# Schedule of the mask row-max pieces and the diagonal build on the vector engine within each chunk's step loop

A Trainium2 kernel in raw Bass, reviewed for correctness before it was run.

## The reference

~~~python
import numpy as np
import jax
import jax.numpy as jnp
def _softmax(x, axis=-1):
    return jax.nn.softmax(x, axis=axis)
def _gelu(x):
    return jax.nn.gelu(x, approximate=True)
def _silu(x):
    return jax.nn.silu(x)
def _sigmoid(x):
    return jax.nn.sigmoid(x)
def _layernorm(x, axis=-1, eps=1e-05):
    m = jnp.mean(x, axis=axis, keepdims=True)
    v = jnp.var(x, axis=axis, keepdims=True)
    return (x - m) / jnp.sqrt(v + eps)
def _scatter_add(tgt, idx, src, axis=0):
    return tgt.at[idx].add(src)
def _segment_sum(src, seg, n):
    return jax.ops.segment_sum(src, seg, n)
kernel_name = 'mk_adj_resnorm_d2_adj_r2_ad8b26'
def setup_inputs(seed: int=0):
    np.random.seed(seed)
    _w = jnp.asarray
    def _rec_inputs():
        import jax
        import jax.numpy as jnp
        _gk = jax.random.key(seed)
        x = -9.806e-05 + 1 * jax.random.normal(jax.random.fold_in(_gk, 1), (4096, 64), jnp.float32)
        _a = jax.random.bernoulli(jax.random.fold_in(_gk, 2), 0.000976562, (4096, 4096))
        _a = jnp.logical_or(_a, jnp.swapaxes(_a, -1, -2))
        _a = jnp.logical_or(_a, jnp.eye(4096, dtype=bool))
        adj = _a.astype(jnp.int32)
        return (x, adj)
    x, adj = _rec_inputs()
    def _L0_gnn_setup():
        import jax, jax.numpy as jnp
        import numpy as np
        ALPHA = 0.2
        NEG_BIG = -9000000000000000.0
        key = jax.random.key(seed)
        k1, k2, k3, k4, k5 = jax.random.split(key, 5)
        N, M, F_in, F_out = (4096, 4096, 64, 64)
        item_embs = jax.random.normal(k1, (N, F_in), dtype=jnp.float32)
        entity_embs = jax.random.normal(k2, (M, F_in), dtype=jnp.float32)
        adj = jax.random.randint(k3, (N, M), 0, 2, dtype=jnp.int32)
        W = jax.random.normal(k4, (F_in, F_out), dtype=jnp.float32)
        a = jax.random.normal(k5, (2 * F_out, 1), dtype=jnp.float32)
        return {'item_embs': item_embs, 'entity_embs': entity_embs, 'adj': adj, 'W': W, 'a': a}
    _L0_gnn_all = _L0_gnn_setup()
    _L0_gnn_in = {k: v for k, v in _L0_gnn_all.items() if k in ('entity_embs', 'W', 'a')}
    del _L0_gnn_all
    def _L1_gnn_setup():
        import jax, jax.numpy as jnp
        import numpy as np
        N = 6144
        IN_C = 64
        OUT_C = 64
        NEG_INF = -1000000000.0
        key = jax.random.key(seed)
        k1, k2, k3, k4 = jax.random.split(key, 4)
        x = jax.random.normal(k1, (N, IN_C), dtype=jnp.float32)
        edge_index = jax.random.randint(k2, (N, N), 0, 2, dtype=jnp.int32)
        weight_w = jax.random.normal(k3, (IN_C, OUT_C), dtype=jnp.float32) * (1.0 / np.sqrt(IN_C))
        weight_a = jax.random.normal(k4, (2 * OUT_C, 1), dtype=jnp.float32) * (1.0 / np.sqrt(OUT_C))
        bias = jnp.zeros((OUT_C,), dtype=jnp.float32)
        return {'x': x, 'edge_index': edge_index, 'weight_w': weight_w, 'weight_a': weight_a, 'bias': bias}
    _L1_gnn_all = _L1_gnn_setup()
    _L1_gnn_in = {k: v for k, v in _L1_gnn_all.items() if k in ('weight_w', 'weight_a', 'bias')}
    del _L1_gnn_all
    return {'x': x, 'adj': adj, 'L0_gnn_entity_embs': _L0_gnn_in['entity_embs'], 'L0_gnn_W': _L0_gnn_in['W'], 'L0_gnn_a': _L0_gnn_in['a'], 'L1_gnn_weight_w': _L1_gnn_in['weight_w'], 'L1_gnn_weight_a': _L1_gnn_in['weight_a'], 'L1_gnn_bias': _L1_gnn_in['bias']}
def reference(x, adj, L0_gnn_entity_embs, L0_gnn_W, L0_gnn_a, L1_gnn_weight_w, L1_gnn_weight_a, L1_gnn_bias):
    import jax
    import jax.numpy as jnp
    def _L0_gnn_ref(item_embs, entity_embs, adj, W, a):
        import jax, jax.numpy as jnp
        import numpy as np
        ALPHA = 0.2
        NEG_BIG = -9000000000000000.0
        F_out = W.shape[1]
        Wh = item_embs @ W
        We = entity_embs @ W
        a1 = a[:F_out, 0]
        a2 = a[F_out:, 0]
        scores = (Wh @ a1)[:, None] + (We @ a2)[None, :]
        e = jnp.where(scores > 0, scores, ALPHA * scores)
        e = jnp.where(adj > 0, e, NEG_BIG)
        attention = jax.nn.softmax(e, axis=1)
        entity_emb_weighted = attention @ entity_embs
        h_prime = entity_emb_weighted + item_embs
        return jax.nn.elu(h_prime)
    def _L1_gnn_ref(x, edge_index, weight_w, weight_a, bias):
        import jax, jax.numpy as jnp
        import numpy as np
        N = 6144
        IN_C = 64
        OUT_C = 64
        NEG_INF = -1000000000.0
        wh = x @ weight_w
        a_src = weight_a[:OUT_C, 0]
        a_dst = weight_a[OUT_C:, 0]
        e = (wh @ a_src)[:, None] + (wh @ a_dst)[None, :]
        e = jax.nn.leaky_relu(e, negative_slope=0.01)
        scores = jnp.where(edge_index > 0, e, NEG_INF)
        attention = jax.nn.softmax(scores, axis=1)
        out = attention @ wh
        return out + bias
    x = _layernorm(x + _L0_gnn_ref(x, L0_gnn_entity_embs, adj, L0_gnn_W, L0_gnn_a), axis=-1)
    x = _layernorm(x + _L1_gnn_ref(x, adj, L1_gnn_weight_w, L1_gnn_weight_a, L1_gnn_bias), axis=-1)
    return x
_drawn_inputs = setup_inputs
def setup_inputs(seed=0):
    import zlib
    import numpy as np
    out = dict(_drawn_inputs(seed))
    spreads = {'L1_gnn_bias': (0.0, 0.1)}
    factors = {}
    for name, (base, spread) in spreads.items():
        noise = np.random.default_rng([zlib.crc32(name.encode()), seed]).standard_normal(out[name].shape)
        drawn = base * np.exp(spread * noise) if base else spread * noise
        out[name] = jnp.asarray(drawn.astype(out[name].dtype))
    for name, factor in factors.items():
        out[name] = (out[name] * factor).astype(out[name].dtype)
    return out
~~~

## The kernel before

This version passed the check below.

Parts that the change does not touch are left out, as marked.

~~~python
from contextlib import ExitStack
import concourse.bass as bass
from concourse import mybir
F32 = mybir.dt.float32
BF16 = mybir.dt.bfloat16
FP8 = mybir.dt.float8e4
I8 = mybir.dt.int8
I32 = mybir.dt.int32
ALU = mybir.AluOpType
ACT = mybir.ActivationFunctionType
AX = mybir.AxisListType
P = 128
ALPHAS = (0.2, 0.01)
LN_EPS = 1e-5
ONE_AS_INT8, HALF_AS_INT8 = 56.0, 48.0
MASK_MARGIN = 60.0
WIDTHS = ((4, 8, 8, 8, 4), (2, 6, 8, 8, 6, 2))
SEEDS = ((20, 26, 26, 12, 0), (26, 22, 18, 10, 0, 0))
def build(nc, x, adj, E, W0, a0, W1, a1, bias, out):
    N, F = x.shape
    F1 = F + 1
    G = 32
    JT = N // P
    chunks = [(l, sum(w[:c]), w[c]) for l, w in enumerate(WIDTHS) for c in range(len(w))]
    NCH = len(chunks)
    NC = len(WIDTHS[0])
    assert all(sum(w) == JT for w in WIDTHS)
    RT = max(max(w) for w in WIDTHS)
    CW = RT * P
    HALF = N // 2
    Q = 4
    QW = N // Q
    BY_ACT = WIDTHS[0][0] + WIDTHS[0][1]
    AHEAD = 2 * (WIDTHS[0][0] + 2)
    EARLY_J = 10
    LAG = 2
    SETUP_AT = 5
    GT = 4
    PB = 3
    ZB = 3
    BANK = 512
    FIRSTS = (0, NC)
    LASTS = (NC - 1, NCH - 1)
    u_scr = nc.dram_tensor("u_row_scratch", [N], BF16, kind="Internal").ap()
    s_scr = nc.dram_tensor("S_rows_scratch", [2, N], F32, kind="Internal").ap()
    with ExitStack() as ctx:
        def sb(name, shape, dt=F32):
            return ctx.enter_context(nc.sbuf_tensor(name, shape, dt))
        def sem(name):
            return ctx.enter_context(nc.semaphore(name))
# ... lines 51 to 56 left out
        VE = sb("VE", [P, JT, F])
        X = sb("X", [P, JT, F])
        junk = sb("junk", [P, 2, 5 * N // 16], I8)
        D = sb("D", [P, 2, RT, P], BF16)
# ... lines 61 to 91 left out
        ext = sb("ext", [P, 3])
        g3 = sb("g3", [P, 3])
        uoff = sb("uoff", [P, 2])
        tmin, halfR, Alo1, Alo2, Alo, K = (sb(n, [P, 1]) for n in ("tmin", "halfR", "Alo1", "Alo2", "Alo", "K"))
        tanh_bias = sb("tanh_bias", [P, 1])
        acol = sb("acol", [F, 4])
        prod = Pm[:, 0:2, :].rearrange("p a b -> p (a b)").rearrange("p (n f) -> p n f", f=F)
        xprod = S_row[:, :, :].rearrange("p a b -> p (a b)").rearrange("p (n f) -> p n f", f=F)
        arep = tB[0:F, :, :].rearrange("p a b -> p (a b)").rearrange("p (k m) -> p k m", m=P)
        wraw = o[0:F, 0:2, 0:F]
        wT = tA[0:F, 0:2, 0:F]
        wabs = tA[:, 2, 0:F]
        colsum = tA[:, 7, 0:F]
        totrep = tAB[0:F, 0:P]
        zps = ctx.enter_context(nc.psum_tensor("zps", [P, ZB, CW], F32))
        acc = ctx.enter_context(nc.psum_tensor("acc", [P, 2, BANK], F32))
        w_loaded, b_loaded, e_loaded, x_loaded = sem("w_loaded"), sem("b_loaded"), sem("e_loaded"), sem("x_loaded")
        adj_landed = [sem("adj_landed0"), sem("adj_landed1")]
        S_landed = [sem("S_landed0"), sem("S_landed1")]
        u_landed = [sem(f"u_landed{c}") for c in range(NC)]
        scr_written, out_written = sem("scr_written"), sem("out_written")
        memsets, ident_done, identb_done = sem("memsets"), sem("ident_done"), sem("identb_done")
        arep_done, wT_turned, wT_saved = sem("arep_done"), sem("wT_turned"), sem("wT_saved")
        wbc_done, wbc_saved, pick_done = sem("wbc_done"), sem("wbc_saved"), sem("pick_done")
        W1d_loaded = sem("W1d_loaded")
        S_first_written = sem("S_first_written")
        S_first_landed = [sem("S_first_landed0"), sem("S_first_landed1")]
        xprod_done, udiag_done, uspread_done, u_saved = (
            sem(n) for n in ("xprod_done", "udiag_done", "uspread_done", "u_saved"))
        ext_done, g3_done, ebias_done = sem("ext_done"), sem("g3_done"), sem("ebias_done")
        uS_ready, uS_turned, rows_saved = sem("uS_ready"), sem("uS_turned"), sem("rows_saved")
        colsum_done, tot_done, totrep_saved = sem("colsum_done"), sem("tot_done"), sem("totrep_saved")
        totW_done, totW_saved = sem("totW_done"), sem("totW_saved")
        tanh_done, compared, max_done, D_ready = sem("tanh_done"), sem("compared"), sem("max_done"), sem("D_ready")
        turned, z_done, exp_done, pv_done = sem("turned"), sem("z_done"), sem("exp_done"), sem("pv_done")
        seed_done = sem("seed_done")
        acc_saved, proj_done, o_saved = sem("acc_saved"), sem("proj_done"), sem("o_saved")
        flag_added, rden_done, min_done, elu_done = sem("flag_added"), sem("rden_done"), sem("min_done"), sem("elu_done")
        y_done, tot1_done, sq_done, tot2_done = sem("y_done"), sem("tot1_done"), sem("sq_done"), sem("tot2_done")
        rstd_done, new_done = sem("rstd_done"), sem("new_done")
        sprod_done, tprod_done = sem("sprod_done"), sem("tprod_done")
        dve_chain, pool_chain = sem("dve_chain"), sem("pool_chain")
        block = ctx.enter_context(nc.Block())
        def layer(C):
            return chunks[C][0]
        def R(C):
            return chunks[C][2]
        def xcols(C):
            return slice(chunks[C][1], chunks[C][1] + chunks[C][2])
        def rows(C):
            return slice(chunks[C][1] * P, (chunks[C][1] + chunks[C][2]) * P)
        def written(event):
            return 32 * min(event, NC - 1) + 16 * (event == NC)
        def early(q):
            n = chunks[NC - 1][1]
            if q == Q - 1:
                return slice(n * P, N)
            return slice(q * n // (Q - 1) * P, (q + 1) * n // (Q - 1) * P)
        def u_of(q):
            return [c for c in range(NC) if early(q).start < rows(c).stop and rows(c).start < early(q).stop]
        users = []
        for C in range(NCH):
            for J in range(JT):
                if C in FIRSTS:
                    users += [("totals", layer(C))] * (J == 2) + [("totals W", layer(C))] * (J == 5)
                else:
                    users += [("sums", C - 1)] * (J == 4) + [("rows", C - 1)] * (J == 22 and layer(C) == 0)
                users += [("step", JT * C + J)]
            if C in LASTS:
                users += [("sums", C)]
                if layer(C) == 0:
                    users += [("u", C), ("rows", C)]
        place = {user: n for n, user in enumerate(users)}
        def buf(what, number):
            return place[what, number] % ZB
        def wait_buf(eng, what, number):
            n = place[what, number]
            if n >= ZB:
                what, number = users[n - ZB]
                eng.wait_ge({"step": exp_done, "sums": o_saved, "rows": rows_saved, "totals": totrep_saved,
                             "totals W": totW_saved, "u": u_saved}[what],
                            {"rows": number + 2, "u": JT // GT + 1}.get(what, number + 1))
        seeded_steps = set()
        for C in range(NCH):
            may = [k for k in range(JT * C, JT * (C + 1)) if place["step", k] >= ZB
                   and users[place["step", k] - ZB][0] == "step" and users[place["step", k] - ZB][1] >= JT * C]
            n = SEEDS[layer(C)][C - FIRSTS[layer(C)]]
            seeded_steps |= {k for i, k in enumerate(may) if (i + 1) * n // len(may) > i * n // len(may)}
        def seeded(k):
            return k in seeded_steps
        def seeds(k):
            return sum(seeded(i) for i in range(k))
        def wait_v(eng, H):
            if H < 2 * BY_ACT:
                eng.wait_ge(tanh_done, H + 1)
            else:
                eng.wait_ge(compared, H + 1 - 2 * BY_ACT)
        def wait_S(eng, C):
            if C < 2:
                eng.wait_ge(S_first_landed[C], 16)
            else:
                eng.wait_ge(S_landed[C % 2], 16 * (C // 2))
        def group_tiles(C):
            return 2 if R(C) > 4 else 1
        def pieces_before(C):
            return Q * sum(R(c) for c in range(C))
        def u_bank(g):
            z = g // 2 % 2 if g < JT // GT else buf("u", NC - 1)
            return zps[:, z, g % 2 * BANK:(g % 2 + 1) * BANK]
        def udiag(g):
            return D[:, g // 2 % 2, g % 2 * GT:(g % 2 + 1) * GT, :]
        def stored(C):
            return 16 * (C - NC + 1)
        def halves_at(C, J):
            if C + 1 >= NC:
                return []
            first, end = max(AHEAD, 2 * chunks[C + 1][1]), 2 * (chunks[C + 1][1] + R(C + 1))
            return [h for h in range(first, end) if (h - first) * 27 // (end - first) == J]
        def pieces_at(C, J):
            if C + 1 == NC:
                n = (Q - 2) * R(NC)
                return [(i, i % R(NC), i // R(NC)) for i in range(n) if EARLY_J + i * (JT - EARLY_J) // n == J]
            if C + 1 == NCH:
                return []
            n = Q * R(C + 1)
            return [(i, i // Q, i % Q) for i in range(n) if i * 28 // n + 1 == J]
        def chain(eng, sem_, count):
            def link(ins):
                count[0] += 1
                ins.then_inc(sem_, 1)
                eng.wait_ge(sem_, count[0])
            return link
        @block.sync
        def _(sp):
            def load_half(H):
                if H >= 2:
                    wait_v(sp, H - 2)
                sp.dma_start(adj_in[:, H % 2, :], adj[H // 2 * P:(H // 2 + 1) * P, H % 2 * HALF:(H % 2 + 1) * HALF])\
                    .then_inc(adj_landed[H % 2], 16)
            def load_S(C):
                if C >= 2:
                    sp.wait_ge(z_done, JT * (C - 1) - seeds(JT * (C - 1)))
                    sp.wait_ge(seed_done, seeds(JT * (C - 1)))
                sp.dma_start(S_row[:, C % 2, 0:R(C) * P], s_scr[layer(C):layer(C) + 1, rows(C)]
                             .broadcast_to([P, R(C) * P])).then_inc(S_landed[C % 2], 16)
            def store_rows(C):
                sp.wait_ge(rows_saved, C + 2)
                if C < NC - 1:
                    sp.dma_start(u_scr[rows(C)].rearrange("(n m) -> n m", m=P), rowsU[0:R(C), :])\
                        .then_inc(scr_written, 16)
                sp.dma_start(s_scr[1, rows(C)].rearrange("(n m) -> n m", m=P), rowsS[0:R(C), :])\
                    .then_inc(scr_written, 16)
            def load_u(C):
                sp.dma_start(u_row[:, rows(C)], u_scr[rows(C)].rearrange("(one n) -> one n", one=1)
                             .broadcast_to([P, R(C) * P])).then_inc(u_landed[C], 16)
            def store_out(C):
                sp.wait_ge(new_done, C + 1)
                sp.dma_start(out[rows(C), :].rearrange("(r p) f -> p r f", p=P), tB[:, 0:R(C), :])\
                    .then_inc(out_written, 16)
            sp.dma_start(wraw[:, 0, :], W0).then_inc(w_loaded, 16)
            for k in range(2):
                sp.dma_start(acol[:, k:k + 1], a0[k * F:(k + 1) * F, :]).then_inc(w_loaded, 16)
            sp.dma_start(VE[:, :, :], E.rearrange("(n p) f -> p n f", p=P)).then_inc(e_loaded, 16)
            for H in range(AHEAD):
                load_half(H)
            for C in range(NCH):
                for J in range(JT):
                    for H in halves_at(C, J):
                        load_half(H)
                if C == NC - 1:
                    sp.wait_ge(max_done, pieces_before(NC))
                    sp.wait_ge(scr_written, written(NC - 2))
                    for c in range(NC - 2):
                        load_u(c)
                    load_S(NC)
                    store_rows(NC - 2)
                    sp.wait_ge(scr_written, written(NC - 1))
                    load_u(NC - 2)
                    store_rows(NC - 1)
                    sp.wait_ge(scr_written, written(NC))
                    load_S(NC + 1)
                elif 1 <= C < NC:
                    store_rows(C - 1)
                    load_S(C + 1)
                elif NC < C < NCH - 1:
                    load_S(C + 1)
                if C > NC:
                    store_out(C - 1)
            store_out(NCH - 1)
            sp.wait_ge(out_written, stored(NCH - 1))
        def epilogue(eng, ns, link, C, sums=None, squares=None, inverse=None, scores=None):
            n = R(C)
            b3 = [P, n, F]
            xs = X[:, xcols(C), :]
            h, tAf, tBf = o[:, 0:n, 0:F], tA[:, 0:n, 0:F], tB[:, 0:n, :]
            def per_row(t):
                return t.unsqueeze(2).broadcast_to(b3)
            def per_feature(t):
                return t.unsqueeze(1).broadcast_to(b3)
            eng.wait_ge(totW_saved, layer(C) + 1)
            eng.wait_ge(proj_done, C + 1)
            eng.wait_ge(D_ready, C + 1)
            link(ns.tensor_tensor(tA[:, 0:n, :], flag[:, C % 2, 0:n].unsqueeze(2).broadcast_to([P, n, F1]),
                                  totW[:, :].unsqueeze(1).broadcast_to([P, n, F1]), ALU.mult))
            eng.wait_ge(o_saved, C + 1)
            ns.tensor_tensor(o[:, 0:n, :], o[:, 0:n, :], tA[:, 0:n, :], ALU.add).then_inc(flag_added, 1)
            if C in LASTS:
                reciprocal(C)
            eng.wait_ge(rden_done, C + 1)
            link(ns.tensor_tensor(h, h, per_row(rden[:, 0:n]), ALU.mult))
            if C == 0:
                eng.wait_ge(x_loaded, 16)
            link(ns.tensor_tensor(tBf, h, xs, ALU.add))
            if layer(C) == 0:
                ns.tensor_scalar(tAf, tBf, 0.0, -3.0e38, ALU.min, ALU.max).then_inc(min_done, 1)
                eng.wait_ge(min_done, C + 1)
                link(ns.tensor_tensor(tBf, tBf, tAf, ALU.subtract))
                link(ns.tensor_tensor(tBf, tBf, xs, ALU.add))
                eng.wait_ge(elu_done, C + 1)
                link(ns.tensor_scalar(h, h, 1.0, -1.0, ALU.mult, ALU.add))
                ns.tensor_tensor(tBf, tBf, h, ALU.add).then_inc(y_done, 1)
            else:
                if C == NC:
                    eng.wait_ge(b_loaded, 16)
                ns.tensor_tensor(tBf, tBf, per_feature(bias_bc[:, :]), ALU.add).then_inc(y_done, 1)
            if C in LASTS:
                sums(C)
            eng.wait_ge(tot1_done, C + 1)
            link(ns.tensor_scalar(mean[:, 0:n], tot1[:, 0:n], -1.0 / F, 0.0, ALU.mult, ALU.add))
            link(ns.tensor_tensor(tBf, tBf, per_row(mean[:, 0:n]), ALU.add))
            ns.tensor_tensor(tAf, tBf, tBf, ALU.mult).then_inc(sq_done, 1)
            (squares if C in LASTS else inverse)(C)
            eng.wait_ge(rstd_done, C + 1)
            ns.tensor_tensor(xs if layer(C) == 0 else tBf, tBf, per_row(rstd[:, 0:n]), ALU.mult).then_inc(new_done, 1)
            if layer(C) == 0:
                eng.wait_ge(new_done, C + 1)
                ns.tensor_tensor(tAf, xs, per_feature(wbc[:, 2, :]), ALU.mult).then_inc(sprod_done, 1)
                ns.tensor_tensor(tBf, xs, per_feature(wbc[:, 3, :]), ALU.mult).then_inc(tprod_done, 1)
                if C in LASTS:
                    scores(C)
        def reciprocal(C):
            nc.vector.wait_ge(flag_added, C + 1)
            nc.vector.reciprocal(rden[:, 0:R(C)], o[:, 0:R(C), F]).then_inc(rden_done, 1)
        @block.gpsimd
        def _(pool):
            link = chain(pool, pool_chain, [0])
            g = nc.gpsimd
            g.memset(identf[:, :], 0.0).then_inc(ident_done, 1)
            g.memset(W1d[:, :], 0.0).then_inc(memsets, 1)
            g.memset(totW[:, F:F1], float(N)).then_inc(memsets, 1)
            g.memset(ones[:, :], 1.0).then_inc(memsets, 1)
# ... lines 343 to 368 left out
            pool.wait_ge(memsets, 5)
            for C in range(NCH):
                if C in LASTS:
                    inverse(C)
# ... lines 373 to 377 left out
        def _(act):
# ... lines 379 to 447 left out
            for H in range(SETUP_AT, AHEAD):
                convert(H)
            for C in range(NCH):
                act.wait_ge(ebias_done, 3 * (layer(C) + 1))
                wait_S(act, C)
                for J in range(JT):
                    k = JT * C + J
                    if C not in FIRSTS:
                        if J == 2:
                            save_acc(C - 1)
                        if J == 5:
                            save_o(C - 1)
                        if J == 10 and layer(C) == 0:
                            elu_exp(C - 1)
                        if J == 23 and layer(C) == 0:
                            save_rows(C - 1)
                    elif J == 3:
# ... lines 465 to 467 left out
                    for H in halves_at(C, J):
                        if H < 2 * BY_ACT:
                            convert(H)
                    if J + 1 < JT and seeded(k + 1):
                        wait_buf(act, "step", k + 1)
                        a.activation(zps[:, buf("step", k + 1), 0:R(C) * P], S_row[:, C % 2, 0:R(C) * P], ACT.Relu,
# ... lines 474 to 492 left out
        def _(dve):
# ... lines 494 to 522 left out
                if l == 0:
                    d.tensor_scalar(uS[:, 1, :], s_col[:, :], -(1.0 - al), None, ALU.mult).then_inc(uS_ready, 1)
                link(d.tensor_scalar(S_col[:, :], s_col[:, :], -(1.0 - al), None, ALU.mult))
                link(d.tensor_scalar(tau_col[:, :], t_col[:, :], 1.0 - al, None, ALU.mult))
                dve.wait_ge(g3_done, l + 1)
                link(d.tensor_scalar(tmin[:, :], g3[:, 1:2], -1.0, None, ALU.mult))
                if l == 0:
                    link(d.tensor_scalar(uoff[:, 0:1], g3[:, 1:2], 1.0, None, ALU.add))
                link(d.tensor_tensor(halfR[:, :], g3[:, 0:1], g3[:, 1:2], ALU.add))
                link(d.tensor_scalar(halfR[:, :], halfR[:, :], 0.5, MASK_MARGIN, ALU.mult, ALU.add))
                link(d.tensor_scalar(Alo1[:, :], g3[:, 2:3], -(1.0 - al), None, ALU.mult))
                link(d.scalar_tensor_tensor(Alo2[:, :], g3[:, 0:1], -al, Alo1[:, :], ALU.mult, ALU.add))
                link(d.scalar_tensor_tensor(Alo[:, :], g3[:, 0:1], -1.0, Alo2[:, :], ALU.mult, ALU.min))
                link(d.tensor_tensor(K[:, :], Alo[:, :], halfR[:, :], ALU.subtract))
                if l:
                    dve.wait_ge(exp_done, JT * NC)
                d.tensor_scalar(ntau_col[:, :], t_col[:, :], al - 1.0, None, ALU.mult).then_inc(ebias_done, 1)
                d.tensor_scalar(ebias[:, 0, :], t_col[:, :], al, K[:, 0:1], ALU.mult, ALU.add).then_inc(ebias_done, 1)
                d.tensor_scalar(ebias[:, 1, :], t_col[:, :], K[:, 0:1], None, ALU.add).then_inc(ebias_done, 1)
            def column_totals(l):
                V = (VE, X)[l]
                d.tensor_reduce(colsum, V[:, :, :].rearrange("p n f -> p f n"), AX.X, ALU.add).then_inc(colsum_done, 1)
            def compare(H):
                dve.wait_ge(adj_landed[H % 2], 16 * (H // 2 + 1))
                d.tensor_scalar(v[:, H // 2, H % 2 * HALF:(H % 2 + 1) * HALF], adj_in[:, H % 2, :], 0.0, 0.5,
                                ALU.is_gt, ALU.subtract, saturate=False).then_inc(compared, 1)
            def row_max(C, n, r, q):
                at = pieces_before(C) + n
                rt = chunks[C][1] + r
                cols = slice(q * QW, (q + 1) * QW)
                if layer(C) == 0:
                    wait_v(dve, 2 * rt + q // 2)
                if C == 0:
                    dve.wait_ge(u_saved, (q + 1) * QW // (GT * P))
                if C == NC:
                    cols = early(q)
                    for c in u_of(q):
                        if c < NC - 1:
                            dve.wait_ge(u_landed[c], 16)
                        else:
                            dve.wait_ge(u_saved, JT // GT + 1)
                if at >= 2:
                    dve.wait_ge(max_done, at - 1)
                d.tensor_tensor_reduce(out=junk[:, at % 2, 0:cols.stop - cols.start],
                                       in0=v_bytes[:, rt, cols], in1=u_row[:, cols], scale=1.0, scalar=-3.0e38,
                                       op0=ALU.mult, op1=ALU.max, accum_out=um[:, r, q:q + 1]).then_inc(max_done, 1)
            def diagonals(C):
                l, xc = layer(C), xcols(C)
                al = ALPHAS[l]
                n = R(C)
                um8_, T_, a_, A_, g_ = (b[:, 0:n] for b in (um8, T8, a8, A8, g8))
                dve.wait_ge(max_done, pieces_before(C + 1))
                link(d.tensor_reduce(um8_, um[:, 0:n, :], AX.X, ALU.max))
                link(d.tensor_tensor(T_, um8_, u_unit[:, xc], ALU.mult))
                link(d.tensor_scalar(T_, T_, uoff[:, l:l + 1], tmin[:, 0:1], ALU.subtract, ALU.max))
                link(d.scalar_tensor_tensor(a_, T_, -al, S_col[:, xc], ALU.mult, ALU.subtract))
                link(d.scalar_tensor_tensor(A_, T_, -1.0, a_, ALU.mult, ALU.min))
                link(d.scalar_tensor_tensor(g_, A_, K[:, 0:1], g_unit[:, xc], ALU.subtract, ALU.mult))
                if C >= 2:
                    dve.wait_ge(flag_added, C - 1)
                    dve.wait_ge(turned, JT * (C - 1))
                link(d.tensor_scalar(flag[:, C % 2, 0:n], um8_, 0.0, 1.0, ALU.is_lt, ALU.mult))
                for r in range(n):
                    last = d.tensor_scalar(D[:, C % 2, r, :], identb[:, :], g8[:, r:r + 1], None, ALU.mult)
                last.then_inc(D_ready, 1)
            def spread_u(g, u, n):
                if g >= GT:
                    dve.wait_ge(uspread_done, g - GT + 1)
                d.tensor_tensor(udiag(g)[:, 0:n, :], identb[:, :].unsqueeze(1).broadcast_to([P, n, P]),
                                u.unsqueeze(2).broadcast_to([P, n, P]), ALU.mult).then_inc(udiag_done, 1)
            def sums(C):
                dve.wait_ge(y_done, C + 1)
                d.tensor_reduce(tot1[:, 0:R(C)], tB[:, 0:R(C), :], AX.X, ALU.add).then_inc(tot1_done, 1)
            def squares(C):
                dve.wait_ge(sq_done, C + 1)
                d.tensor_reduce(tot2[:, 0:R(C)], tA[:, 0:R(C), 0:F], AX.X, ALU.add).then_inc(tot2_done, 1)
            def scores(C):
                xc = xcols(C)
                dve.wait_ge(sprod_done, C + 1)
                link(d.tensor_reduce(s_col[:, xc], tA[:, 0:R(C), 0:F], AX.X, ALU.add))
                dve.wait_ge(tprod_done, C + 1)
                link(d.tensor_reduce(t_col[:, xc], tB[:, 0:R(C), :], AX.X, ALU.add))
                dve.wait_ge(uS_turned, C + 1)
                d.tensor_scalar(uS[:, 0, 0:R(C)], t_col[:, xc], uoff[:, 1:2], None, ALU.add)
                d.tensor_scalar(uS[:, 1, 0:R(C)], s_col[:, xc], -(1.0 - ALPHAS[1]), None, ALU.mult)\
                    .then_inc(uS_ready, 1)
            scalars(0)
            link(d.tensor_scalar(uS[:, 0, :], t_col[:, :], uoff[:, 0:1], None, ALU.add))
            for g in range(JT // GT):
                spread_u(g, uS[:, 0, g * GT:(g + 1) * GT], GT)
            dve.wait_ge(uS_turned, 1)
            d.tensor_copy(rowsS[:, :], acc[0:JT, 1, 0:P]).then_inc(rows_saved, 1)
            link(d.scalar_tensor_tensor(wabs, wbc[:, 3, :], -1.0, wbc[:, 3, :], ALU.mult, ALU.max))
            link(d.tensor_reduce(uoff[:, 1:2], wabs, AX.X, ALU.add))
            link(d.tensor_scalar(uoff[:, 1:2], uoff[:, 1:2], float(F) ** 0.5, 1.0, ALU.mult, ALU.add))
            dve.wait_ge(memsets, 9)
            for n in range(Q * R(0)):
                row_max(0, n, n // Q, n % Q)
            diagonals(0)
            for C in range(NCH):
                wait_S(dve, C)
                nxt = C + 1
                for J in range(JT):
                    k = JT * C + J
                    if C not in FIRSTS:
                        if J == 7:
                            reciprocal(C - 1)
                        if J == 13:
                            sums(C - 1)
                        if J == 17:
                            squares(C - 1)
                        if J == 21 and layer(C) == 0:
                            scores(C - 1)
                    if not seeded(k):
                        dve.wait_ge(turned, k + 1)
                        z = zps[:, buf("step", k), 0:R(C) * P]
                        d.scalar_tensor_tensor(z, S_row[:, C % 2, 0:R(C) * P], tau_col[:, J:J + 1], z,
                                               ALU.max, ALU.add).then_inc(z_done, 1)
                    if J == 1 and C in FIRSTS:
                        column_totals(layer(C))
                    for H in halves_at(C, J):
                        if H >= 2 * BY_ACT:
                            compare(H)
                    for n, r, q in pieces_at(C, J):
                        row_max(nxt, n, r, q)
                    if J == JT - 2 and nxt < NCH and nxt != NC:
                        diagonals(nxt)
                if C == NC - 1:
                    for n in range((Q - 2) * R(NC), (Q - 1) * R(NC)):
                        row_max(NC, n, n % R(NC), n // R(NC))
                    epilogue(dve, d, link, C, sums, squares, None, scores)
                    dve.wait_ge(uS_ready, NC + 1)
                    spread_u(JT // GT, uS[:, 0, 0:R(C)], R(C))
                    scalars(1)
                    for n in range((Q - 1) * R(NC), Q * R(NC)):
                        row_max(NC, n, n % R(NC), n // R(NC))
                    diagonals(NC)
                if C == NCH - 1:
                    epilogue(dve, d, link, C, sums, squares)
        @block.tensor
        def _(pe):
            t = nc.tensor
            pe.wait_ge(w_loaded, 96)
            pe.wait_ge(ident_done, 2)
            for l in range(2):
                last = t.transpose(zps[0:F, l, 0:F], wraw[:, l, :], identf[0:F, 0:F])
            last.then_inc(wT_turned, 1)
            pe.wait_ge(arep_done, 4)
            pe.wait_ge(wT_saved, 1)
            for k in range(4):
                last = t.matmul(zps[:, 1, BANK + k * F:BANK + (k + 1) * F], arep[:, k, :], wT[:, k // 2, :],
                                start=True, stop=True)
            last.then_inc(wbc_done, 1)
            def turn_rows(C):
                pe.wait_ge(uS_ready, C + 2)
                wait_buf(pe, "rows", C)
                z, n = buf("rows", C), R(C)
                if C < NC - 1:
                    t.transpose(zps[0:n, z, 0:P], uS[:, 0, 0:n], identf[:, :])
                t.transpose(zps[0:n, z, BANK:BANK + P], uS[:, 1, 0:n], identf[:, :]).then_inc(uS_turned, 1)
            def spread_u(g, n):
                pe.wait_ge(udiag_done, g + 1)
                if g == JT // GT:
                    wait_buf(pe, "u", NC - 1)
                elif g >= GT:
                    pe.wait_ge(u_saved, g - GT + 1)
                t.matmul(u_bank(g)[:, 0:n * P], onesb[:, :], udiag(g)[:, 0:n, :].rearrange("p n m -> p (n m)"),
                         start=True, stop=True).then_inc(uspread_done, 1)
            def totals(l):
                pe.wait_ge(colsum_done, l + 1)
                wait_buf(pe, "totals", l)
                t.matmul(zps[0:F, buf("totals", l), 0:1], colsum, ones[:, 0:1], start=True, stop=True)\
                    .then_inc(tot_done, 1)
            def totals_W(l):
                pe.wait_ge(totrep_saved, l + 1)
                wait_buf(pe, "totals W", l)
                t.matmul(zps[:, buf("totals W", l), 0:F], totrep, (identf, W1d)[l][0:F, 0:F],
                         start=True, stop=True).then_inc(totW_done, 1)
            def project(C):
                pe.wait_ge(acc_saved, C + 1)
                wait_buf(pe, "sums", C)
                z = buf("sums", C)
                for r in range(R(C) // 2):
                    t.matmul(zps[:, z, r * P:(r + 1) * P], acc_sums[:, r * P:(r + 1) * P],
                             (identf, W1d)[layer(C)][:, :], start=True, stop=True)
                n, groups = group_tiles(C), R(C) // group_tiles(C)
                for r in range(n):
                    last = t.matmul(zps[:, z, BANK + r * 4:BANK + r * 4 + groups],
                                    acc_dens[0:groups * G, r * P:(r + 1) * P], pick[0:groups * G, 0:groups],
                                    start=True, stop=True)
                last.then_inc(proj_done, 1)
            def product(k):
                C, J = k // JT, k % JT
                if J == 0:
                    if C == 0:
                        pe.wait_ge(rows_saved, 1)
                    else:
                        pe.wait_ge(acc_saved, C)
                pe.wait_ge(exp_done, k + 1)
                V, w = (VE, X)[layer(C)], R(C) // 2 * P
                first, end = J == 0, J == JT - 1
                for s in range(2):
                    t.matmul(acc[s * F:(s + 1) * F, 0, 0:w], V[:, J, :], Pm[:, k % PB, s * w:(s + 1) * w],
                             start=first, stop=end)
                w = group_tiles(C) * P
                for q in range(R(C) * P // w):
                    last = t.matmul(acc[q * G:(q + 1) * G, 1, 0:w], ones[:, :],
                                    Pm[:, k % PB, q * w:(q + 1) * w], start=first, stop=end)
                last.then_inc(pv_done, 1)
            pe.wait_ge(uS_ready, 1)
            t.transpose(acc[0:JT, 1, 0:P], uS[:, 1, 0:JT], identf[:, :]).then_inc(uS_turned, 1)
            pe.wait_ge(memsets, 5)
            pe.wait_ge(pick_done, 1)
            pe.wait_ge(W1d_loaded, 32)
            pe.wait_ge(wbc_saved, 1)
            for g in range(JT // GT):
                spread_u(g, GT)
            pe.wait_ge(u_saved, JT // GT)
            for C in range(NCH):
                pe.wait_ge(D_ready, C + 1)
                for J in range(JT):
                    k = JT * C + J
                    if C not in FIRSTS:
                        if J == 4:
                            project(C - 1)
                        if J == 22 and layer(C) == 0:
                            turn_rows(C - 1)
                    elif J == 2:
                        totals(layer(C))
                    elif J == 5:
                        totals_W(layer(C))
                    if seeded(k):
                        pe.wait_ge(seed_done, seeds(k) + 1)
                    else:
                        wait_buf(pe, "step", k)
                    for r in range(R(C)):
                        last = t.matmul(zps[:, buf("step", k), r * P:(r + 1) * P],
                                        v[:, chunks[C][1] + r, J * P:(J + 1) * P], D[:, C % 2, r, :],
                                        start=(r * P % BANK == 0 and not seeded(k)), stop=True,
                                        skip_group_check=True)
                    last.then_inc(turned, 1)
                    if k - LAG >= JT * FIRSTS[layer(C)]:
                        product(k - LAG)
                if C in LASTS:
                    for k in range(JT * (C + 1) - LAG, JT * (C + 1)):
                        product(k)
                    project(C)
                    if layer(C) == 0:
                        spread_u(JT // GT, R(C))
                        turn_rows(C)
_INS = ["x", "adj", "L0_gnn_entity_embs", "L0_gnn_W", "L0_gnn_a", "L1_gnn_weight_w", "L1_gnn_weight_a", "L1_gnn_bias"]
def kernel(**inputs):
# ... lines 775 to 779 left out
    for name in _INS:
        a = _np.ascontiguousarray(inputs[name])
        arrays[f"in_{name}"] = a
        args.append(nc.dram_tensor(f"in_{name}", a.shape, mybir.dt.from_np(a.dtype), kind="ExternalInput").ap())
    out = nc.dram_tensor("out", inputs["x"].shape, F32, kind="ExternalOutput").ap()
    build(nc, *args, out)
    r = _run(nc, [arrays], core_ids=[0])
    return r.results[0]["out"]
~~~

## The change

The row maxima of the next chunk are spread over steps 0 to 25 of the current chunk instead of steps 1 to 28. The diagonals made from them are built at step 27 instead of step 30. `D_ready` then rises a few steps before the chunk ends, so the tensor engine can begin the next chunk's products without waiting at the boundary for the vector engine's chain of small operations.

~~~diff
--- before.py
+++ after.py
@@ -213,9 +213,9 @@
                 return [(i, i % R(NC), i // R(NC)) for i in range(n) if EARLY_J + i * (JT - EARLY_J) // n == J]
             if C + 1 == NCH:
                 return []
             n = Q * R(C + 1)
-            return [(i, i // Q, i % Q) for i in range(n) if i * 28 // n + 1 == J]
+            return [(i, i // Q, i % Q) for i in range(n) if i * 26 // n == J]
         def chain(eng, sem_, count):
             def link(ins):
                 count[0] += 1
                 ins.then_inc(sem_, 1)
@@ -644,9 +644,9 @@
                         if H >= 2 * BY_ACT:
                             compare(H)
                     for n, r, q in pieces_at(C, J):
                         row_max(nxt, n, r, q)
-                    if J == JT - 2 and nxt < NCH and nxt != NC:
+                    if J == JT - 5 and nxt < NCH and nxt != NC:
                         diagonals(nxt)
                 if C == NC - 1:
                     for n in range((Q - 2) * R(NC), (Q - 1) * R(NC)):
                         row_max(NC, n, n % R(NC), n // R(NC))
~~~

## The check

The check is the build for the chip, then a run in the instruction-level simulator with its race detector on. The run must end, and the outputs must be finite and agree with the reference within bounds. The ways it can end:

A. it passes
B. a data race: two accesses to the same memory (SBUF, PSUM or DRAM) that nothing orders, a PSUM bank conflict among them
C. a semaphore race: a wait that different increments can meet, or an increment or clear that is not ordered with a wait and can change what the wait sees
D. deadlock or hang: instructions wait on each other for ever, whether the build finds the cycle, the simulator stops, or the run times out
E. NaN or inf turns up in an output or on the way
F. wrong values: finite, but they differ from the reference by more than the check allows
G. a read of memory that was never written or still holds another tile's data, or an access out of bounds
H. the build refuses the kernel: no space, an operand or instruction that the hardware rules do not allow, or a check of the builder such as low-precision accumulation
I. the chip stops the program with an error

## The review, before the run

The change moves two things inside the vector engine's own stream. `row_max` pieces of chunk C+1 now run at `i * 26 // n`, and `diagonals(nxt)` at `JT - 5`. Buffers and semaphores are the same, so the question is which producers the moved work may now overtake.

**Mask halves against row-max pieces (least trust).** `row_max` in layer 0 starts with `wait_v(dve, 2 * rt + q // 2)`. With r = i // 4 and q = i % 4, piece i needs half i // 2 of its chunk. `halves_at` is unchanged and places half j of cnt at step `j * 27 // cnt`. Within one step, `compare(H)` precedes the pieces, so a piece is safe only if its step is not before its half's step.

- Old schedule for a chunk of 8 tiles: piece 2j runs at 28j // 16 + 1, which is never before 27j // 16.
- New schedule: piece 2j runs at 26j // 16. The slope is now smaller than the halves' slope and the +1 is gone.

**C = 0, preparing chunk 1.** The halves loaded in the loop are 12 to 23, all below `2 * BY_ACT` = 24, so ScalarE converts them. Half 12+m is converted at 27m // 12, and its first piece runs at (8+2m)·26 // 32. For m = 9, 10, 11 this gives 20/21, 22/22 and 24/24. The converter comes early in its step and needs nothing from the waiting piece. This chunk is safe.

**C = 1, preparing chunk 2 (tiles 12–19).** Halves 24 to 39 are all at or above 24, so VectorE itself compares them.
- Half steps: 24 at J=0, 25 at J=1, 26 at J=3, 27 at 81 // 16 = J=5.
- Piece 6 runs at 156 // 32 = J=4. It has r=1, q=2, rt=13, so it needs half 27.
- Its wait is `eng.wait_ge(compared, H + 1 - 2 * BY_ACT)`, that is `compared >= 4`.
- By J=4 only three compares have been issued. The fourth, `compare(27)`, stands one step later in the same instruction stream.

The only increment of `compared` shown is the one in `compare`, and the loop reaches it only through `halves_at`. The Trainium skill's PSUM page describes VectorE's queue as strict FIFO, so nothing can pull the later compare ahead of the blocked wait. VectorE stops at C=1, J=4.

The rest follows. SP's `load_half(29)` waits for the same fourth compare. ScalarE lacks `z_done` or a later value, and the tensor engine runs out of score buffers. The same inversion exists for chunk 3 and, with cnt = 8, for chunk 4: j=3 gives piece step 9 against half step 10.

**Diagonals at J = 27.** The last piece is at 31·26 // 32 = 25, so `max_done >= pieces_before(C + 1)` is satisfiable by program order. For C >= 2 the wait `turned >= JT * (C - 1)` covers chunk C - 2's reads of `D[:, C % 2]`, and `flag_added >= C - 1` covers `flag`; both were due by about J=7. Safe.

**`um` and `junk`.** Pieces now begin at J=0, but the previous `diagonals` reads `um` in a linked operation on the same engine, so its read of `um` is complete. `junk` is still guarded by `max_done >= at - 1`. No new race.

**Layer boundary.** `C + 1 == NC` keeps its own schedule and waits, and `nxt != NC` still excludes the in-loop diagonals there. Unchanged.

**Layer 1 pieces.** They have no `wait_v`, and `u_row` is complete before `diagonals(NC)`. Safe.

**Numerics, shapes, space, PSUM use.** Operands and arithmetic are unchanged, and the earlier version built and passed. No new PSUM access appears, and the seeds depend on `place` and `SEEDS`, which the change does not touch.

Chances: A 2%, B 1%, C 0.5%, D 95%, E 0.3%, F 0.4%, G 0.4%, H 0.3%, I 0.1%.
Forecast: D

## The result

The version deadlocked.

~~~text
DeadlockException: Deadlock detected!
simulate(): machine quiescent with 41 timeline(s) still parked — deadlock:
  core 0 I-113: parked on SemWait { wait: SyncWait { sync_type: semaphore, id: 144, ant_name: Some("compared"), wait_mode: sem_ge_imm, wait_value: Some(4), wait_reg: None }, receive_overhead_ns: 0 }
  core 0 I-2506: parked on SemWait { wait: SyncWait { sync_type: semaphore, id: 144, ant_name: Some("compared"), wait_mode: sem_ge_imm, wait_value: Some(4), wait_reg: None }, receive_overhead_ns: 11 }
  core 0 I-279: parked on SemWait { wait: SyncWait { sync_type: semaphore, id: 156, ant_name: Some("rden_done"), wait_mode: sem_ge_imm, wait_value: Some(1), wait_reg: None }, receive_overhead_ns: 35 }
  core 0 I-281: parked on DeviceAcquire { device: Engine { engine: Pool, component: WAIT_STAGE }, role: OTHER, parts: DeviceParts { mask: 65535, mode: 0 } }
  core 0 I-4386: parked on DeviceAcquire { device: Engine { engine: PE, component: WAIT_STAGE }, role: OTHER, parts: DeviceParts { mask: 65535, mode: 0 } }
  core 0 I-4386: parked on SemWait { wait: SyncWait { sync_type: semaphore, id: 151, ant_name: Some("seed_done"), wait_mode: sem_ge_imm, wait_value: Some(24), wait_reg: None }, receive_overhead_ns: 29 }
  core 0 I-4387: parked on DeviceAcquire { device: Engine { engine: PE, component: WAIT_STAGE }, role: OTHER, parts: DeviceParts { mask: 65535, mode: 0 } }
  core 0 I-4388: parked on DeviceAcquire { device: Engine { engine: PE, component: WAIT_STAGE }, role: OTHER, parts: DeviceParts { mask: 65535, mode: 0 } }
  core 0 I-4389: parked on DeviceAcquire { device: Engine { engine: PE, component: WAIT_STAGE }, role: OTHER, parts: DeviceParts { mask: 65535, mode: 0 } }
  core 0 I-4390: parked on DeviceAcquire { device: Engine { engine: PE, component: WAIT_STAGE }, role: OTHER, parts: DeviceParts { mask: 65535, mode: 0 } }
  core 0 I-4391: parked on DeviceAcquire { device: Engine { engine: PE, component: WAIT_STAGE }, role: OTHER, parts: DeviceParts { mask: 65535, mode: 0 } }
  core 0 I-4392: parked on DeviceAcquire { device: Engine { engine: PE, component: WAIT_STAGE }, role: OTHER, parts: DeviceParts { mask: 65535, mode: 0 } }
  core 0 I-4393: parked on DeviceAcquire { device: Engine { engine: PE, component: WAIT_STAGE }, role: OTHER, parts: DeviceParts { mask: 65535, mode: 0 } }
  core 0 I-4399: parked on DeviceAcquire { device: Eng
~~~

## The repair

A later version passed the same check. Against the failing version:

~~~diff
--- before.py
+++ after.py
@@ -208,19 +208,19 @@
             first, end = max(AHEAD, 2 * chunks[C + 1][1]), 2 * (chunks[C + 1][1] + R(C + 1))
             return [h for h in range(first, end) if (h - first) * 27 // (end - first) == J]
         def pieces_at(C, J):
             if C + 1 == NC:
                 n = (Q - 2) * R(NC)
                 return [(i, i % R(NC), i // R(NC)) for i in range(n) if EARLY_J + i * (JT - EARLY_J) // n == J]
             if C + 1 == NCH:
                 return []
             n = Q * R(C + 1)
-            return [(i, i // Q, i % Q) for i in range(n) if i * 26 // n == J]
+            return [(i, i // Q, i % Q) for i in range(n) if i * 27 // n == J]
         def chain(eng, sem_, count):
             def link(ins):
                 count[0] += 1
                 ins.then_inc(sem_, 1)
                 eng.wait_ge(sem_, count[0])
             return link
         @block.sync
         def _(sp):
             def load_half(H):
@@ -639,19 +639,19 @@
                         d.scalar_tensor_tensor(z, S_row[:, C % 2, 0:R(C) * P], tau_col[:, J:J + 1], z,
                                                ALU.max, ALU.add).then_inc(z_done, 1)
                     if J == 1 and C in FIRSTS:
                         column_totals(layer(C))
                     for H in halves_at(C, J):
                         if H >= 2 * BY_ACT:
                             compare(H)
                     for n, r, q in pieces_at(C, J):
                         row_max(nxt, n, r, q)
-                    if J == JT - 5 and nxt < NCH and nxt != NC:
+                    if J == JT - 4 and nxt < NCH and nxt != NC:
                         diagonals(nxt)
                 if C == NC - 1:
                     for n in range((Q - 2) * R(NC), (Q - 1) * R(NC)):
                         row_max(NC, n, n % R(NC), n // R(NC))
                     epilogue(dve, d, link, C, sums, squares, None, scores)
                     dve.wait_ge(uS_ready, NC + 1)
                     spread_u(JT // GT, uS[:, 0, 0:R(C)], R(C))
                     scalars(1)
                     for n in range((Q - 1) * R(NC), Q * R(NC)):
~~~

## Which parts matter

Each of these was run through the same check:

- only the part of the repair at lines 217 to 217 (from `return [(i, i // Q, i % Q) for i in range(n) if i * 26 // n == J]`) of the failing version: passed the check
- only the part of the repair at lines 648 to 648 (from `if J == JT - 5 and nxt < NCH and nxt != NC:`) of the failing version: deadlocked, as before

## Why

**The fault** is the failing version's line `return [(i, i // Q, i % Q) for i in range(n) if i * 26 // n == J]`. It lets a row-max piece come earlier in VectorE's stream than the compare it waits for.

The compares are placed by `halves_at`, which the change leaves alone: half j of cnt runs at step `j * 27 // cnt`. A layer-0 piece i starts with `wait_v(dve, 2 * rt + q // 2)`. With r = i // 4 and q = i % 4, that is half i // 2 of its chunk.

**The order at C = 1, preparing chunk 2 (tiles 12 to 19).** `halves_at` gives first = 24 and end = 40, so cnt is 16 and n is 32. `2 * BY_ACT` is 24, so VectorE itself compares all of these halves.

- Halves 24, 25, 26 and 27 fall at J = 0, 1, 3 and 5 (27·3 // 16 = 5).
- Pieces 0 to 6 fall at J = 0, 0, 1, 2, 3, 4 and 4 (26·6 // 32 = 4).
- Piece 6 has r = 1 and q = 2, so rt = 13 and it needs half 27. `wait_v` makes this `compared` >= 27 + 1 − 24 = 4.

In code order the waiter, piece 6, stands at J = 4. The holder, `compare(27)`, stands at J = 5 of the same stream. At J = 4 `compared` is 3. VectorE therefore waits for an instruction it can reach only after the wait.

**The tool's message fits.** Two entries are parked on `compared` with value 4. One fits piece 6. The other fits SP: `load_half(29)` calls `wait_v(sp, 27)`, which is the same value. Half 27 itself is not held up by SP, since its load needs only `compared` >= 2.

The other semaphore waits in the printed part follow from this one:

- Pool's `rden_done` >= 1 fits chunk 0's epilogue, whose call on Pool is in the lines left out. Its `reciprocal(C - 1)` stands at J = 7 of C = 1 on VectorE, behind the stop.
- PE's `seed_done` >= 24 is chunk 0's 20 seeds plus the fourth of chunk 1. By `SEEDS` and `ZB`, chunk 1's first seeded steps are J = 4, 5, 7 and 8, so PE stands at J = 8.
- Step J = 6 is not seeded and needs VectorE's `z_done`, which fits ScalarE stalling there before the J = 8 seed. Its exp lines are left out, so that link is inferred.

**The repair.** `i * 27 // n` is the part that cures it; that part alone passed. Piece 2j now falls at 54j // 32 = 27j // 16, exactly its half's step, and piece 2j + 1 never earlier. Within a step the `compare(H)` loop stands before the `row_max` loop. The same equality holds for chunk 3, and for chunk 4 at cnt = 8 and n = 16. The order is put right, so this is a cure and not a silencing of the check.

Moving `diagonals` from `JT - 5` to `JT - 4` has nothing to do with the deadlock: alone it deadlocked as before. With the first part alone, the last piece is at 31·27 // 32 = 26 and the diagonals at 27, still in order.

**Not settled.** The list of parked instructions is cut off, and the text does not say which of I-113 and I-2506 is on VectorE. The same inversion in the failing version for chunk 3 (piece 6 at J = 4, half at J = 5) and chunk 4 (piece 6 at J = 9, half at J = 10) was never reached (not run).

## On a chip

It would hang on a chip as well, because the code puts the wait for the fourth `compared` ahead of every remaining `compared` increment shown, in one engine's in-order stream. The Trainium skill's "Debugging Trainium Hangs" page lists unsatisfiable semaphore waits among the causes of kernel hangs. No run on a chip is shown.

## The review in hindsight

The review was right, and forecast the exact wait. The deciding step was to set the two integer schedules side by side and evaluate them for a chunk whose halves VectorE compares itself: "Half steps: 24 at J=0, 25 at J=1, 26 at J=3, 27 at 81 // 16 = J=5" against "Piece 6 runs at 156 // 32 = J=4". It also separated chunk 1, where ScalarE converts the halves and a piece waiting in the same step is harmless. The run bears that out, since it got as far as `compared` >= 4. Its `load_half(29)` fits the second entry on `compared`.

One detail was off. "the tensor engine runs out of score buffers" was stated without a count; the message shows PE on `seed_done` >= 24. Counting the seeded steps of chunk 1 from `SEEDS` (J = 4, 5, 7, 8) together with ScalarE's inferred stall at J = 6, would have pointed to PE stopping at a seed rather than at a free buffer. This does not touch the cause or the letter.

## What to carry to other kernels

When a producer and its consumer are spread over the same loop by two separate integer formulas, a change to either slope or offset needs the steps listed item by item, for each width the loop takes. If both are issued on one in-order engine, a consumer even one step early waits on an instruction behind itself. Where they share a step, check which loop comes first in the body. A consumer fed by another engine can survive the same shift if that engine does not in turn wait on the consumer, so do not leave out the part of the range where producer and consumer share an engine.
